# A change to a kernel

A Trainium2 kernel in raw Bass. Each change is traced through the code before it is run; then its result is given, and at the end why.

## The inputs

From the reference program:

~~~python
kernel_name = 'mk_flamingo_gated_d1_seqx_r8_75d11d'
~~~

The reference program's inputs, by name, type and shape:

~~~text
x: float32 [4, 512, 128]
ctx_1024: float32 [4, 77, 128]
mask_BxS2_bk0: bool [4, 77]
g_xattn: float32 [1]
g_ffn: float32 [1]
L0_xattn_W_Q: float32 [128, 128]
L0_xattn_b_Q: float32 [128]
L0_xattn_W_K: float32 [128, 128]
L0_xattn_b_K: float32 [128]
L0_xattn_W_V: float32 [128, 128]
L0_xattn_b_V: float32 [128]
L0_xattn_W_O: float32 [128, 128]
L0_xattn_b_O: float32 [128]
L0_ffn_Wr: float32 [128, 8]
L0_ffn_Wg: float32 [8, 128, 64]
L0_ffn_Wu: float32 [8, 128, 64]
L0_ffn_Wd: float32 [8, 64, 128]
L0_ffn_Sg: float32 [128, 128]
L0_ffn_Su: float32 [128, 128]
L0_ffn_Sd: float32 [128, 128]
L0_ffn_expert_bias: float32 [8]
~~~

## The kernel

This version passes the check below. Parts that the changes do not touch are left out, as marked.

~~~python
from contextlib import ExitStack
import concourse.bass as bass
from concourse import mybir
F32 = mybir.dt.float32
F32R = mybir.dt.float32r
U8 = mybir.dt.uint8
ALU = mybir.AluOpType
ACT = mybir.ActivationFunctionType
AX = mybir.AxisListType
P = 128
B = 4
S = 512
D = 128
NT = S // P
H = 16
DH = D // H
LK = 77
G = 4
HG = H // G
GR = HG * DH
TERMS = 3
KR = TERMS * GR
MR = 2 * HG
GK = HG * LK
HALF = 2 * GK
NC = 5
CH = 2 * NC
GS = 436
E = 8
FE = 64
EC = E * FE // P
FC = EC + 1
EPS = 1e-5
QB = 3
PR = 4
HR = 4
LAG = 2
CHUNKS = CH * B
FFN = FC * B
MAX_RUN = [2, 2, 2, 2, 2, 1, 1]
MAXJ = [(0, 6), (6, 12), (12, 16)]
def chunk_rows(c):
    return min(P, HALF - P * c)
def kx_parts(half, c):
    parts = []
    if P * c < GK:
        parts.append((2 * half, 2 * half * GS + P * c))
    if P * c + chunk_rows(c) > GK:
        parts.append((2 * half + 1, 2 * half * GS + P + P * c))
    return parts
STEP = {
    "ln1_stats": [None, None, 0, 6], "ln1_apply": [None, None, 1, 8],
    "t1": [None, None, 2, 12], "xnt": [None, None, 1, 12], "q": [None, None, 3, 14],
    "qh": [None, None, 2, 12], "ql": [None, None, 4, 14],
    "k": [None, None, 4, 14], "kx": [None, None, 4, 14], "v": [None, 3, 5, 14], "vr": [1, 5, 8, 16],
    "mx": [None, 0, 9, 20], "split_max": [None, 6, 16, 26], "mt": [None, 7, 17, 27],
    "inverse0": [9, 16, 25, 37], "normalise0": [10, 18, 27, 39], "inverse1": [12, 22, 31, None], "normalise1": [14, 24, 33, None],
    "last_normalise": [41, 42],
    "project": [15, 24, 34, 47], "residual": [15, 25, 35, 47], "ln2": [17, 27, 36, 48], "t2": [18, 28, 39, 49],
    "x2h": [17, 27, 38, 49], "x2l": [18, 28, 39, 49], "logits": [19, 29, 41, 50], "sum": [19, 30, 41, 49], "first_pick": [20, 31, 44, 49], "pick": [22, 32, 45, 50],
    "weights": [24, 34, 46, 52], "rt": [27, 35, 48, 54],
    "wo": [0], "bo": [1], "bias": [6],
}
def due(stage, step):
    return [b for b, at in enumerate(STEP[stage]) if at == step]
def max_due(step):
    return [(b, n) for b in range(B) if STEP["mx"][b] is not None and 0 <= step - STEP["mx"][b] < len(MAX_RUN)
            for n in range(sum(MAX_RUN[:step - STEP["mx"][b]]), sum(MAX_RUN[:step - STEP["mx"][b] + 1]))]
def repeats_due(step):
    return [(b, i) for b in range(B) for i in range(3) if STEP["vr"][b] is not None and STEP["vr"][b] + i == step]
def drain_order():
    order = [("k", 0), ("k", 1), ("v", 0)] + [("mx", 0, n) for n in range(3 * NT)] + [("mt", 0)]
    for step in range(CHUNKS + FFN):
# ... lines 74 to 81 left out
DRAIN = {use: n for n, use in enumerate(drain_order())}
def ffn_chunk(n):
    b, k = n // FC, n % FC
    return b, (k - 1) % FC if b < B - 1 else k
def build(nc, x, ctx, mask, mask_t, g_att, g_ffn, w_q, b_q, b_qx, w_k, b_k, w_v, b_v, w_o, b_o,
          w_r, w_g, w_u, w_d, s_g, s_u, s_d, e_bias, out):
    with ExitStack() as stack:
        def sb(name, shape, dt=F32):
            return stack.enter_context(nc.sbuf_tensor(name, shape, dt))
        def ps(name):
            return stack.enter_context(nc.psum_tensor(name, [P, 512], F32))
        def sem(name):
            return stack.enter_context(nc.semaphore(name))
        X = sb("X", [P, B, NT, D])
        XR = sb("XR", [P, B, NT, D])
        CTX = sb("CTX", [LK, B, D])
        MASK8 = sb("MASK8", [LK, B, LK], U8); MASKT = sb("MASKT", [LK, B], U8)
        WQ = sb("WQ", [D, D]); WK = sb("WK", [D, D]); WV = sb("WV", [D, D]); WO = sb("WO", [D, D])
        BQ = sb("BQ", [D, 1]); BV = sb("BV", [D, 1]); BO = sb("BO", [P, D])
        BK = sb("BK", [KR, G]); BQX = sb("BQX", [KR, G])
        GATES = sb("GATES", [P, 2]); TG = sb("TG", [P, 2])
        WR = sb("WR", [D, E]); EB = sb("EB", [P, E])
        WGU = sb("WGU", [D, 2, FC * P])
        WD = sb("WD", [P, FC, D])
        ID = sb("ID", [P, P])
        NEG_HALF = sb("NEG_HALF", [P, NT]); EULER = sb("EULER", [P, NT])
        RANK = sb("RANK", [P, E])
        WKX = sb("WKX", [D, G, TERMS, GR])
        WOG = sb("WOG", [D, D])
        BVB = sb("BVB", [D, P])
        BIAS = sb("BIAS", [P, D])
        SEL = sb("SEL", [LK, 3, LK], F32R)
        BD = sb("BD", [P, NC, H // 2, DH])
        MK = sb("MK", [KR, HG])
        MI = sb("MI", [P, HG])
        MIH = sb("MIH", [2 * H, H])
        SELE0 = sb("SELE0", [2 * E, E])
        SELE = sb("SELE", [2 * E, E, FE], F32R)
        WGUH = sb("WGUH", [D, 2, FC * P], F32R); WGUL = sb("WGUL", [D, 2, FC * P], F32R)
        WRX = sb("WRX", [D, 2, E], F32R)
        WDG = sb("WDG", [P, FC, D])
        INV = sb("INV", [LK, B, LK]); RV = sb("RV", [LK, B])
        NV = sb("NV", [LK, B]); NV1 = sb("NV1", [LK, B]); RNV = sb("RNV", [LK, B])
        VC = sb("VC", [LK, B]); ALLM = sb("ALLM", [LK, B]); VE = sb("VE", [LK, B])
        AI = sb("AI", [LK, B, 2, LK])
        CT = sb("CT", [D, B, 2, LK])
        ST1 = sb("ST1", [P, B, NT, 6]); MV1 = sb("MV1", [P, B, NT, 2])
        VE1 = sb("VE1", [P, B, NT]); RS1 = sb("RS1", [P, B, NT])
        XN = sb("XN", [P, 2, NT, D]); XNT = sb("XNT", [D, 2, S])
        QH = sb("QH", [D, 2, S], F32R); QL = sb("QL", [D, 2, S], F32R)
        QX = sb("QX", [KR + MR, QB, G, S], F32R)
        KF = sb("KF", [KR, 2, G, LK]); KS = sb("KS", [KR, 2, G, LK], F32R)
        KX = sb("KX", [KR + MR, QB, G * GS], F32R)
        VF = sb("VF", [LK, 2, 2, D // 2])
        VRH = sb("VRH", [LK, 2, 4, D // 2], F32R); VRL = sb("VRL", [LK, 2, 2, D // 2], F32R)
        VBD = sb("VBD", [P, QB, NC, 2, P])
        MX = sb("MX", [P, B, NT, H])
        MHL = sb("MHL", [P, B, NT, G, 2, HG], F32R)
        MT = sb("MT", [2 * H, 2, S], F32R)
        PROB = sb("PROB", [P, PR, S])
        LD = sb("LD", [P, S]); RD = sb("RD", [P, S])
        AT = sb("AT", [D, S])
# ... lines 144 to 147 left out
        WQX = PROB[:, 0, 0:TERMS * D].rearrange("p (g j r) -> p g j r", g=G, j=TERMS)
        IND = X2L[0:2 * H].rearrange("p b s -> p (b s)")[:, S:S + H * LK]
        LG = sb("LG", [P, B, NT, E]); LG2 = sb("LG2", [P, B, NT, E])
        EQ = sb("EQ", [P, B, 2, NT, E]); CA = sb("CA", [P, B, 2, NT, E]); OH = sb("OH", [P, B, 2, NT, E])
        M12 = sb("M12", [P, B, 2, NT]); RK = sb("RK", [P, B, 2, NT])
        DM = sb("DM", [P, B, NT]); EX = sb("EX", [P, B, NT]); SM = sb("SM", [P, B, NT])
        W1 = sb("W1", [P, B, NT]); W2 = sb("W2", [P, B, NT])
        RA = sb("RA", [P, B, NT, E]); RB = sb("RB", [P, B, NT, E]); RW = sb("RW", [P, B, NT, E])
        RHL = sb("RHL", [P, B, NT, 2, E], F32R)
        RWT = sb("RWT", [2 * E, B, S], F32R)
        AR = sb("AR", [P, 2, S])
        SL, HID, OUT = XNT, PROB, XN
        dring = [ps("dring0"), ps("dring1")]
        sring = [ps("sring0"), ps("sring1")]
        acc = [ps("acc0"), ps("acc1")]
        pre = ps("pre")
        post = ps("post")
        rw_bank, y_bank = acc[0], [pre, acc[1]]
        d_x = [sem(f"d_x{b}") for b in range(B)]
        d_mask = sem("d_mask"); d_ctx = sem("d_ctx"); d_att = sem("d_att"); d_ffn = sem("d_ffn")
        d_wq = sem("d_wq"); d_wk = sem("d_wk"); d_wv = sem("d_wv"); d_gate = sem("d_gate"); d_bq = sem("d_bq"); d_bq1 = sem("d_bq1")
        d_bk = sem("d_bk")
        d_q = [sem(f"d_q{b}") for b in range(B)]
        d_m = [sem(f"d_m{b}") for b in range(B)]
        d_out = [sem(f"d_out{b}") for b in range(B)]
        pool_step = sem("pool_step")
        const_ready = sem("const_ready")
        xb_ready = sem("xb_ready"); rs1_ready = sem("rs1_ready"); rs2_ready = sem("rs2_ready")
        ex_ready = sem("ex_ready"); wffn_ready = sem("wffn_ready")
        dve = sem("dve")
        prep = sem("prep")
        var1_ready = sem("var1_ready"); xn_ready = sem("xn_ready"); ql_ready = sem("ql_ready")
        ct_ready = sem("ct_ready"); ks_ready = sem("ks_ready"); vr_ready = sem("vr_ready")
        mhl_ready = sem("mhl_ready")
        bias_ready = sem("bias_ready")
        drained = sem("drained")
        at_ready = sem("at_ready"); x1_ready = sem("x1_ready"); var2_ready = sem("var2_ready")
        xn2_ready = sem("xn2_ready"); x2l_ready = sem("x2l_ready"); lg_ready = sem("lg_ready")
        dm_ready = sem("dm_ready"); rhl_ready = sem("rhl_ready")
        ar_ready = sem("ar_ready"); out_ready = sem("out_ready")
        wqx_ready = sem("wqx_ready"); q0h_ready = sem("q0h_ready"); q0l_ready = sem("q0l_ready")
        ct_done = sem("ct_done"); q0_done = sem("q0_done")
        tanh_ready = sem("tanh_ready"); ind_ready = sem("ind_ready")
        xnt_ready = sem("xnt_ready"); qh_ready = sem("qh_ready"); kx_ready = sem("kx_ready")
        exp_ready = sem("exp_ready"); ln_ready = sem("ln_ready"); rd_ready = sem("rd_ready")
        x2h_ready = sem("x2h_ready"); silu_ready = sem("silu_ready")
        filled = sem("filled")
        t1_done = sem("t1_done"); q_done = sem("q_done"); bo_done = sem("bo_done")
        s_done = sem("s_done"); pv_done = sem("pv_done");
        o_done = sem("o_done"); t2_done = sem("t2_done"); lg_done = sem("lg_done");
        gate_done = sem("gate_done"); rw_done = sem("rw_done"); y_chunk = sem("y_chunk"); y_done = sem("y_done")
        last_hidden = sem("last_hidden")
        PREP_MK, PREP_MI, PREP_MIH, PREP_SELE0, PREP_SEL, PREP_SELE, PREP_AI, PREP_AI2, PREP_WO, PREP_BVB = range(1, 11)
        CONST_ID, CONST_PAD, CONST_BD, CONST_RANK = 1, 2, 4, 5
        Q0_BANK = [sring[0], sring[1], acc[0], acc[1]]
        block = stack.enter_context(nc.Block())
        def tok(ap, b):
            return ap.rearrange("b (p t) d -> b p t d", t=NT)[b]
        def col(ap):
            return ap.rearrange("(p o) -> p o", o=1)
        def on_all(ap, n):
            return ap.rearrange("(o k) -> o k", o=1).to_broadcast([n, ap.shape[0]])
        @block.sync
        def _(sp):
            sp.dma_start(X[:, 0], tok(x, 0)).then_inc(d_x[0], 16)
            sp.dma_start(MASK8[:], mask.rearrange("(o b) k -> o b k", o=1).to_broadcast([LK, B, LK])).then_inc(d_mask, 16)
            sp.dma_start(MASKT[:], mask_t).then_inc(d_mask, 16)
            sp.dma_start(CTX[:], ctx.rearrange("b k d -> k b d")).then_inc(d_ctx, 16)
            sp.dma_start(X[:, 1], tok(x, 1)).then_inc(d_x[1], 16)
            sp.dma_start(WV[:], w_v).then_inc(d_wv, 16)
            sp.dma_start(BQ[:], col(b_q)).then_inc(d_bq1, 16)
            sp.dma_start(X[:, 2], tok(x, 2)).then_inc(d_x[2], 16)
            sp.dma_start(X[:, 3], tok(x, 3)).then_inc(d_x[3], 16)
            def send_q(b):
                if b >= QB:
                    sp.wait_ge(s_done, CH * (b - QB + 1))
                sp.wait_ge(qh_ready, b)
                for term, src in enumerate((QH, QH, QL)):
                    if src is QL:
                        sp.wait_ge(ql_ready, b)
                    for g in range(G):
                        rows = slice(GR * g, GR * g + GR)
                        sp.dma_start(QX[GR * term:GR * term + GR, b % QB, g, :].bitcast(F32),
                                     src[rows, b % 2, :].bitcast(F32)).then_inc(d_q[b], 16)
            def send_max(b):
                if b >= QB:
                    sp.wait_ge(s_done, CH * (b - QB + 1))
                sp.wait_ge(drained, DRAIN[("mt", b)] + 1)
                for g in range(G):
                    sp.dma_start(QX[KR:KR + MR, b % QB, g, :].bitcast(F32),
                                 MT[MR * g:MR * g + MR, b % 2, :].bitcast(F32)).then_inc(d_m[b], 16)
            sp.dma_start(WGU[:, 0, 0:EC * P].rearrange("d (e f) -> d e f", e=E), w_g.rearrange("e d f -> d e f")).then_inc(d_ffn, 16)
            sp.dma_start(WGU[:, 1, 0:EC * P].rearrange("d (e f) -> d e f", e=E), w_u.rearrange("e d f -> d e f")).then_inc(d_ffn, 16)
            sp.dma_start(WGU[:, 0, EC * P:], s_g).then_inc(d_ffn, 16)
            sp.dma_start(WGU[:, 1, EC * P:], s_u).then_inc(d_ffn, 16)
            sp.dma_start(WD[:, 0:EC, :], w_d.rearrange("(c e) f d -> (e f) c d", c=EC)).then_inc(d_ffn, 16)
            sp.dma_start(WD[:, EC, :], s_d).then_inc(d_ffn, 16)
            sp.dma_start(WR[:], w_r).then_inc(d_ffn, 16)
            send_q(1)
            for now in range(CHUNKS):
                for b in due("q", now):
                    send_q(b)
                for b in due("mt", now):
                    send_max(b)
            for b in range(B - 1):
                sp.wait_ge(out_ready, b + 1)
                sp.dma_start(tok(out, b), OUT[:, b % 2]).then_inc(d_out[b], 16)
            for half in range(2):
                tiles = slice(NT // 2 * half, NT // 2 * (half + 1))
                sp.wait_ge(out_ready, B + half)
                sp.dma_start(tok(out, B - 1)[:, tiles], OUT[:, (B - 1) % 2, tiles]).then_inc(d_out[B - 1], 16)
            for b in range(B):
                sp.wait_ge(d_out[b], 32 if b == B - 1 else 16)
        @block.gpsimd
        def _(pool):
            steps = [0]
            def step(ins):
                steps[0] += 1
                ins.then_inc(pool_step, 1)
                pool.wait_ge(pool_step, steps[0])
# ... lines 268 to 274 left out
            def rstd(mv, ve, rs, b, ready):
                step(pool.tensor_scalar(ve[:, b], mv[:, b, :, 1], EPS, None, ALU.add))
                pool.tensor_tensor(rs[:, b], ve[:, b], NEG_HALF[:], ALU.pow).then_inc(ready, 1)
# ... lines 278 to 288 left out
            pool.dma_start(GATES[:, 0:1], on_all(g_att, P)).then_inc(d_gate, 16)
            pool.dma_start(GATES[:, 1:2], on_all(g_ffn, P)).then_inc(d_gate, 16)
            pool.dma_start(WO[:], w_o).then_inc(d_att, 16)
            pool.dma_start(BV[:], col(b_v)).then_inc(d_att, 16)
            pool.dma_start(BO[:], on_all(b_o, P)).then_inc(d_att, 16)
            pool.dma_start(EB[:], on_all(e_bias, P)).then_inc(d_att, 16)
            for e in range(E):
                last = pool.memset(RANK[:, e:e + 1], float(E - e))
                if e < E - 1:
                    step(last)
            last.then_inc(const_ready, 1)
            def residual_bias(b):
                pool.wait_ge(d_x[b], 16)
                pool.wait_ge(bias_ready, 1)
                pool.tensor_tensor(XR[:, b], X[:, b], BIAS[:].unsqueeze(1).to_broadcast([P, NT, D]), ALU.add).then_inc(xb_ready, 1)
            pool.wait_ge(d_ffn, 16 * 7)
            pool.tensor_copy(WGUH[:], WGU[:]).then_inc(wffn_ready, 1)
            pool.tensor_copy(WRX[:, 0], WR[:]).then_inc(wffn_ready, 1)
            pool.wait_ge(wffn_ready, 2)
            pool.tensor_tensor(WRX[:, 1], WR[:], WRX[:, 0].bitcast(F32), ALU.subtract).then_inc(wffn_ready, 1)
            pool.tensor_tensor(WGUL[:], WGU[:], WGUH[:].bitcast(F32), ALU.subtract).then_inc(wffn_ready, 1)
            pool.wait_ge(tanh_ready, 1)
            pool.tensor_scalar(WDG[:], WD[:], TG[:, 1:2], None, ALU.mult).then_inc(wffn_ready, 1)
            pool.wait_ge(var1_ready, 3)
            rstd(MV1, VE1, RS1, 2, rs1_ready)
            pool.wait_ge(var1_ready, 4)
            rstd(MV1, VE1, RS1, 3, rs1_ready)
            residual_bias(0)
            for now in range(CHUNKS + FFN):
                for b in due("project", now):
                    if b + 1 < B:
                        residual_bias(b + 1)
                for b in due("residual", now):
                    pool.wait_ge(var2_ready, b + 1)
                    rstd(MV2, VE2, RS2, b, rs2_ready)
                for b in due("pick", now):
                    pool.wait_ge(dm_ready, b + 1)
                    pool.tensor_tensor(EX[:, b], EULER[:], DM[:, b], ALU.pow).then_inc(ex_ready, 1)
        @block.scalar
        def _(act):
            nc.scalar.preload_act_table_set("natural_log_exp_and_others")
            act.dma_start(WQ[:], w_q).then_inc(d_wq, 16)
            act.dma_start(WK[:], w_k).then_inc(d_wk, 16)
            for term in range(TERMS):
                act.dma_start(BQX[GR * term:GR * term + GR, :], b_qx).then_inc(d_bq, 16)
            def repeated(wx, w):
                return act.activation(wx, w[:].rearrange("p (g r) -> p g r", g=G).unsqueeze(2).to_broadcast([D, G, TERMS, GR]), ACT.Copy)
# ... lines 336 to 339 left out
            def xnt(b):
                act.wait_ge(t1_done, b + 1)
                if b == 2:
                    act.wait_ge(q0_done, G)
                if b == 3:
                    act.wait_ge(q_done, 1)
                act.activation(XNT[:, b % 2], pre[:], ACT.Copy).then_inc(xnt_ready, 1)
            def qh(b):
                act.wait_ge(q_done, b)
                if b >= 3:
                    act.wait_ge(d_q[b - 2], 16 * TERMS * G)
                act.activation(QH[:, b % 2], pre[:], ACT.Identity, bias=BQ[:]).then_inc(qh_ready, 1)
            def first_context(pair):
                act.wait_ge(ct_done, pair + 1)
                act.activation(CT[:, 2 * pair:2 * pair + 2].rearrange("p b a k -> p (b a k)"), post[:, 0:4 * LK], ACT.Copy).then_inc(ct_ready, 1)
            def first_queries(g):
                act.wait_ge(q0_done, g + 1)
                act.activation(QX[0:KR, 0, g], Q0_BANK[g][0:KR, :], ACT.Identity, bias=BQX[:, g:g + 1]).then_inc(q0h_ready, 1)
            def indicator(s):
                act.activation(KX[KR:KR + MR, s].rearrange("p (g c) -> p g c", g=G)[:, :, 0:GK]
                               .rearrange("p g (h k) -> p g h k", h=HG),
                               MI[KR:KR + MR, :].unsqueeze(1).unsqueeze(3).to_broadcast([MR, G, HG, LK]),
                               ACT.Copy).then_inc(ind_ready, 1)
            def kx(b, heads=range(HG)):
                act.wait_ge(ks_ready, b + 1)
                if b >= QB:
                    act.wait_ge(s_done, CH * (b - QB + 1))
                for h in heads:
                    act.activation(KX[0:KR, b % QB].rearrange("p (g c) -> p g c", g=G)[:, :, LK * h:LK * h + LK],
                                   KS[:, b % 2].bitcast(F32), ACT.Copy, scale=MK[:, h:h + 1]).then_inc(kx_ready, 1)
            def exp(n):
                rows = chunk_rows(n % NC)
                act.wait_ge(s_done, n + 1)
                if n >= PR:
                    act.wait_ge(pv_done, n - PR + 1)
                act.activation(PROB[0:rows, n % PR], sring[n % 2][0:rows, :], ACT.Exp, scale=DH ** -0.5).then_inc(exp_ready, 1)
            def inverse(b, half):
                n = 2 * b + half
                num, den = (slice(0, 64), slice(64, P)) if half == 0 else (slice(64, P), slice(0, 64))
                act.wait_ge(pv_done, NC * (n + 1))
                act.activation(LD[num], acc[n % 2][den, :], ACT.Ln).then_inc(ln_ready, 1)
                act.wait_ge(ln_ready, n + 1)
                if n >= 2:
                    act.wait_ge(at_ready, n - 1)
                act.activation(RD[num], LD[num], ACT.Exp, scale=-1.0).then_inc(rd_ready, 1)
            def x2h(b):
                act.wait_ge(t2_done, b + 1)
                act.activation(X2H[:, b], post[:], ACT.Copy).then_inc(x2h_ready, 1)
# ... lines 388 to 408 left out
            def silu(n):
                act.wait_ge(gate_done, n + 1)
                if n >= 2:
                    act.wait_ge(drained, DRAIN[("up", n - 2)] + 1)
                act.activation(SL[:, n % 2], sring[n % 2][:], ACT.Silu).then_inc(silu_ready, 1)
# ... lines 414 to 431 left out
        def _(v):
            steps = [0]
            def step(ins):
                steps[0] += 1
                ins.then_inc(dve, 1)
                v.wait_ge(dve, steps[0])
            def mark(ins):
                steps[0] += 1
                ins.then_inc(dve, 1)
                return steps[0]
# ... lines 442 to 450 left out
            def ln1_stats(b):
                v.wait_ge(d_x[b], 16)
                stats(X, ST1, MV1, b, var1_ready)
            def ln1_apply(b):
                v.wait_ge(rs1_ready, b + 1)
                if b >= 2:
                    v.wait_ge(t1_done, b - 1)
                for t in range(NT):
                    v.tensor_scalar(XN[:, b % 2, t], X[:, b, t], MV1[:, b, t, 0:1], RS1[:, b, t:t + 1],
                                    ALU.subtract, ALU.mult).then_inc(xn_ready, 1)
            def ql(b):
                v.wait_ge(q_done, b)
                v.wait_ge(qh_ready, b)
                if b >= 3:
                    v.wait_ge(d_q[b - 2], 16 * TERMS * G)
                v.scalar_tensor_tensor(QL[:, b % 2], pre[:], BQ[:], QH[:, b % 2].bitcast(F32), ALU.add, ALU.subtract).then_inc(ql_ready, 1)
            def first_queries(g):
                lo = slice(2 * GR, KR)
                v.wait_ge(q0h_ready, g + 1)
                v.scalar_tensor_tensor(QX[lo, 0, g], Q0_BANK[g][lo, :], BQX[lo, g:g + 1], QX[lo, 0, g].bitcast(F32),
                                       ALU.add, ALU.subtract).then_inc(q0l_ready, 1)
            def full(use):
                v.wait_ge(filled, DRAIN[use] + 1)
                return dring[DRAIN[use] % 2]
# ... lines 475 to 502 left out
            def maximum(b, n):
                bank = full(("mx", b, n))
                h0, h1 = MAXJ[n % 3]
                v.tensor_reduce(MX[:, b, n // 3, h0:h1], bank[:, 0:(h1 - h0) * LK].rearrange("p (h k) -> p h k", k=LK), AX.X, ALU.max).then_inc(drained, 1)
            def split_max(b):
                v.wait_ge(drained, DRAIN[("mx", b, 3 * NT - 1)] + 1)
                mx = MX[:, b].rearrange("p t (g r) -> p (t g) r", g=G)
                hl = MHL[:, b].rearrange("p t g m r -> p (t g) m r")
                step(v.tensor_scalar(hl[:, :, 0, :], mx, -1.0, None, ALU.mult))
                v.scalar_tensor_tensor(hl[:, :, 1, :], mx, -1.0, hl[:, :, 0, :].bitcast(F32), ALU.mult, ALU.subtract).then_inc(mhl_ready, 1)
            def max_rows(b):
                bank = full(("mt", b))
                if b == 2:
                    v.wait_ge(s_done, CH)
                if b == 3:
                    v.wait_ge(d_m[1], 16 * G)
                v.tensor_copy(MT[:, b % 2], bank[0:2 * H, :]).then_inc(drained, 1)
            def normalise(b, half):
                n = 2 * b + half
                num = slice(0, 64) if half == 0 else slice(64, P)
                v.wait_ge(rd_ready, n + 1)
                if b >= 1:
                    v.wait_ge(o_done, b)
                v.tensor_tensor(AT[num], acc[n % 2][num, :], RD[num], ALU.mult).then_inc(at_ready, 1)
# ... lines 527 to 538 left out
            def residual(b):
                v.wait_ge(o_done, b + 1)
                v.wait_ge(xb_ready, b + 1)
                v.tensor_tensor(XR[:, b].rearrange("p t d -> p (t d)"), post[:], XR[:, b].rearrange("p t d -> p (t d)"), ALU.add).then_inc(x1_ready, 1)
                v.wait_ge(x1_ready, b + 1)
                stats(XR, ST2, MV2, b, var2_ready)
            def ln2_apply(b):
                v.wait_ge(rs2_ready, b + 1)
                if b >= 1:
                    v.wait_ge(t2_done, b)
                for t in range(NT):
                    v.tensor_scalar(XN2[:, t], XR[:, b, t], MV2[:, b, t, 0:1], RS2[:, b, t:t + 1],
                                    ALU.subtract, ALU.mult).then_inc(xn2_ready, 1)
            def x2l(b):
                v.wait_ge(x2h_ready, b + 1)
                v.tensor_tensor(X2L[:, b], post[:], X2H[:, b].bitcast(F32), ALU.subtract).then_inc(x2l_ready, 1)
            def over_experts(a):
                return a.unsqueeze(2).to_broadcast([P, NT, E])
            def over_tiles(a):
                return a.unsqueeze(1).to_broadcast([P, NT, E])
            def pick(b, k, logits):
                step(v.tensor_reduce(M12[:, b, k], logits, AX.X, ALU.max))
                step(v.tensor_tensor(EQ[:, b, k], logits, over_experts(M12[:, b, k]), ALU.is_equal))
                step(v.tensor_tensor(CA[:, b, k], EQ[:, b, k], over_tiles(RANK[:]), ALU.mult))
                step(v.tensor_reduce(RK[:, b, k], CA[:, b, k], AX.X, ALU.max))
                step(v.tensor_tensor(OH[:, b, k], over_tiles(RANK[:]), over_experts(RK[:, b, k]), ALU.is_equal))
            def logit_sum(b):
                v.wait_ge(lg_done, b + 1)
                v.tensor_reduce(LG2[:, b], post[:, 0:NT * 2 * E].rearrange("p (t m e) -> p t e m", t=NT, m=2), AX.X, ALU.add).then_inc(lg_ready, 1)
            def first_pick(b):
                v.wait_ge(lg_ready, b + 1)
                v.wait_ge(const_ready, CONST_RANK)
                step(v.tensor_tensor(LG[:, b], LG2[:, b], over_tiles(EB[:]), ALU.add))
                pick(b, 0, LG[:, b])
                step(v.scalar_tensor_tensor(LG2[:, b], OH[:, b, 0], -3.0e38, LG[:, b], ALU.mult, ALU.add))
            def second_pick(b):
                pick(b, 1, LG2[:, b])
                v.tensor_tensor(DM[:, b], M12[:, b, 1], M12[:, b, 0], ALU.subtract).then_inc(dm_ready, 1)
            def route_weights(b):
                v.wait_ge(ex_ready, b + 1)
                step(v.tensor_scalar(SM[:, b], EX[:, b], 1.0, None, ALU.add))
                step(v.reciprocal(W1[:, b], SM[:, b]))
                step(v.tensor_tensor(W2[:, b], EX[:, b], W1[:, b], ALU.mult))
                mark(v.tensor_tensor(RA[:, b], OH[:, b, 0], over_experts(W1[:, b]), ALU.mult))
                step(v.tensor_tensor(RB[:, b], OH[:, b, 1], over_experts(W2[:, b]), ALU.mult))
                step(v.tensor_tensor(RW[:, b], RA[:, b], RB[:, b], ALU.add))
                step(v.tensor_copy(RHL[:, b, :, 0], RW[:, b]))
                v.tensor_tensor(RHL[:, b, :, 1], RW[:, b], RHL[:, b, :, 0].bitcast(F32), ALU.subtract).then_inc(rhl_ready, 1)
            def finish_rows(b):
                v.wait_ge(y_done, b + 1)
                if b >= 2:
                    v.wait_ge(d_out[b - 2], 16)
                bank = y_bank[b % 2]
                v.tensor_tensor(OUT[:, b % 2].rearrange("p t d -> p (t d)"), bank[:], XR[:, b].rearrange("p t d -> p (t d)"), ALU.add).then_inc(out_ready, 1)
            v.wait_ge(const_ready, CONST_ID)
            v.tensor_reduce(MK[:], ID[0:KR, 0:KR].rearrange("p (j h d) -> p h j d", j=TERMS, h=HG), AX.XY, ALU.add).then_inc(prep, 1)
            v.tensor_reduce(MI[KR:KR + MR], ID[KR:KR + MR, KR:KR + MR].rearrange("p (j h) -> p h j", h=HG), AX.X, ALU.add).then_inc(prep, 1)
            v.tensor_reduce(MIH[:].rearrange("p (g h) -> p g h", g=G), ID[0:2 * H, 0:2 * H].rearrange("p (g j h) -> p g h j", g=G, j=2), AX.X, ALU.add).then_inc(prep, 1)
            v.tensor_reduce(SELE0[:], ID[0:2 * E, 0:2 * E].rearrange("p (j e) -> p e j", j=2), AX.X, ALU.add).then_inc(prep, 1)
            v.tensor_copy(SEL[:], ID[0:LK, 0:LK].unsqueeze(1).to_broadcast([LK, 3, LK])).then_inc(prep, 1)
            v.wait_ge(prep, PREP_SELE0)
            v.tensor_copy(SELE[:], SELE0[:].unsqueeze(2).to_broadcast([2 * E, E, FE])).then_inc(prep, 1)
            ln1_stats(0)
            v.wait_ge(d_mask, 32)
            mark(v.tensor_scalar(VC[:], MASKT[:], -1.0, 1.0, ALU.mult, ALU.add))
            step(v.tensor_copy(INV[:], MASK8[:]))
            step(v.tensor_reduce(NV[:], INV[:], AX.X, ALU.add))
            step(v.tensor_scalar(NV1[:], NV[:], -1.0, float(LK), ALU.mult, ALU.add))
# ... lines 607 to 613 left out
            def mixing(b0, b1):
# ... lines 615 to 617 left out
                for b in range(b0, b1):
                    last = v.scalar_tensor_tensor(AI[:, b, 0], INV[:, b], RV[:, b:b + 1], AI[:, b, 0], ALU.mult, ALU.add)
                    if b < b1 - 1:
                        mark(last)
                last.then_inc(prep, 1)
            mixing(0, 2)
            ln1_stats(1)
# ... lines 625 to 641 left out
            def hidden(n):
                b, c = ffn_chunk(n)
                bank = full(("up", n))
                if n < HR:
                    v.wait_ge(pv_done, CHUNKS - HR + n + 1)
                elif (n - HR) % FC < FC - 1:
                    v.wait_ge(y_chunk, (n - HR) - (n - HR) // FC + 1)
                else:
                    v.wait_ge(y_done, (n - HR) // FC + 1)
                v.wait_ge(silu_ready, n + 1)
                if n == FFN - 1:
                    for at in (slice(0, S // 2), slice(S // 2, S)):
                        v.tensor_tensor(HID[:, n % HR, at], SL[:, n % 2, at], bank[:, at], ALU.mult).then_inc(last_hidden, 1)
                elif c == FC - 1:
                    v.tensor_tensor(HID[:, n % HR], SL[:, n % 2], bank[:], ALU.mult).then_inc(drained, 1)
                else:
                    v.wait_ge(rw_done, EC * b + c + 1)
                    v.tensor_tensor(AR[:, n % 2], SL[:, n % 2], rw_bank[:], ALU.mult).then_inc(ar_ready, 1)
                    v.wait_ge(ar_ready, EC * b + c + 1)
                    v.tensor_tensor(HID[:, n % HR], AR[:, n % 2], bank[:], ALU.mult).then_inc(drained, 1)
            for now in range(CHUNKS + FFN):
                if now >= CHUNKS:
                    hidden(now - CHUNKS)
                for half in range(2):
                    for b in due(f"normalise{half}", now):
                        normalise(b, half)
                for part in due("last_normalise", now):
                    last_normalise(part)
                for b, n in max_due(now):
# ... lines 671 to 675 left out
                for _ in due("wo", now):
                    v.wait_ge(tanh_ready, 1)
                    v.wait_ge(d_att, 64)
                    v.tensor_scalar(WOG[:], WO[:], TG[:, 0:1], None, ALU.mult).then_inc(prep, 1)
                    v.tensor_copy(BVB[:], BV[:].to_broadcast([D, P])).then_inc(prep, 1)
                for _ in due("bias", now):
                    v.wait_ge(bo_done, 1)
                    v.scalar_tensor_tensor(BIAS[:], BO[:], TG[:, 0:1], post[:, 0:D], ALU.mult, ALU.add).then_inc(bias_ready, 1)
                for b in due("mt", now):
                    max_rows(b)
# ... lines 686 to 703 left out
                for b in due("first_pick", now):
                    first_pick(b)
                for b in due("pick", now):
                    second_pick(b)
                for b in due("weights", now):
                    route_weights(b)
                for b in due("rt", now):
                    v.tensor_copy(RWT[:, b], full(("rt", b))[0:2 * E, :]).then_inc(drained, 1)
                if now > CHUNKS + FC and (now - CHUNKS) % FC == LAG:
                    finish_rows((now - CHUNKS) // FC - 1)
            v.wait_ge(d_out[B - 3], 16)
            for half in range(2):
                v.wait_ge(y_done, B + half)
                tiles = slice(NT // 2 * half, NT // 2 * (half + 1))
                v.tensor_tensor(OUT[:, (B - 1) % 2, tiles], (y_bank[(B - 1) % 2], post)[half][:].rearrange("p (t d) -> p t d", t=NT)[:, tiles],
                                XR[:, B - 1, tiles], ALU.add).then_inc(out_ready, 1)
        @block.tensor
        def _(pe):
            def drained_bank(use):
                n = DRAIN[use]
                if n >= 2:
                    pe.wait_ge(drained, n - 1)
                return dring[n % 2]
            def t1(b):
                pe.wait_ge(xn_ready, NT * (b + 1))
                if b == 1:
                    pe.wait_ge(xnt_ready, 1)
# ... lines 731 to 736 left out
            def q(b):
                pe.wait_ge(xnt_ready, b + 1)
                pe.matmul(pre[:], WQ[:], XNT[:, b % 2], start=True, stop=True).then_inc(q_done, 1)
            def context(pair):
                if pair > 0:
                    pe.wait_ge(ct_ready, pair)
                for b in (2 * pair, 2 * pair + 1):
                    at = 2 * LK * (b - 2 * pair)
                    last = pe.matmul(post[:, at:at + 2 * LK], CTX[:, b], AI[:, b].rearrange("p a k -> p (a k)"), start=True, stop=True)
                last.then_inc(ct_done, 1)
            def first_queries(g):
                pe.matmul(Q0_BANK[g][0:KR, :], WQX[:, g].rearrange("p j r -> p (j r)"), XNT[:, 0], start=True, stop=True).then_inc(q0_done, 1)
            def keys_k(b):
                bank = drained_bank(("k", b))
                pe.wait_ge(ct_ready, b // 2 + 1)
                for g in range(G):
                    last = pe.matmul(bank[0:KR, LK * g:LK * g + LK], WKX[:, g].rearrange("p a r -> p (a r)"), CT[:, b, 0],
                                     start=True, stop=True)
                last.then_inc(filled, 1)
            def keys_v(b):
                bank = drained_bank(("v", b))
                pe.matmul(bank[0:LK, 0:D], CT[:, b, 1], WV[:], start=True, stop=True).then_inc(filled, 1)
# ... lines 759 to 781 left out
            def max_rows(b):
                bank = drained_bank(("mt", b))
                pe.wait_ge(mhl_ready, b + 1)
                for t in range(NT):
                    last = pe.transpose(bank[0:2 * H, P * t:P * t + P], MHL[:, b, t].rearrange("p g m r -> p (g m r)").bitcast(F32), ID[:])
                last.then_inc(filled, 1)
            def scores(n):
# ... lines 789 to 798 left out
                if b == 0:
                    at = half * HALF + P * c
                    last = pe.matmul(sring[n % 2][0:rows, :], IND[:, at:at + rows], MT[:, 0], start=False, stop=True)
                last.then_inc(s_done, 1)
            def weigh(n):
                b, i = n // CH, n % CH
                half, c = i // NC, i % NC
                rows = chunk_rows(c)
                if c == 0 and 2 * b + half >= 2:
                    pe.wait_ge(at_ready, 2 * b + half - 1)
                pe.wait_ge(exp_ready, n + 1)
                last = pe.matmul(acc[(2 * b + half) % 2][:], VBD[0:rows, b % QB, c, half], PROB[0:rows, n % PR],
                                 start=(c == 0), stop=(c == NC - 1))
                last.then_inc(pv_done, 1)
            def project(b):
                pe.wait_ge(at_ready, 2 * b + 2)
                pe.wait_ge(*((lg_ready, b) if b >= 1 else (bias_ready, 1)))
                for t in range(NT):
                    last = pe.matmul(post[:, D * t:D * t + D], AT[:, P * t:P * t + P], WOG[:], start=True, stop=True)
                last.then_inc(o_done, 1)
            def t2(b):
                pe.wait_ge(xn2_ready, NT * (b + 1))
                for t in range(NT):
                    last = pe.transpose(post[:, P * t:P * t + P], XN2[:, t], ID[:])
                last.then_inc(t2_done, 1)
            def logits(b):
                pe.wait_ge(x2l_ready, b + 1)
                if b == 0:
                    pe.wait_ge(wffn_ready, 3)
                for t in range(NT):
                    toks = slice(P * t, P * t + P)
                    at = 2 * E * t
                    pe.matmul(post[:, at:at + 2 * E], X2H[:, b, toks], WRX[:].rearrange("d m e -> d (m e)"), start=True, stop=False)
                    last = pe.matmul(post[:, at:at + E], X2L[:, b, toks], WRX[:, 0], start=False, stop=True)
                last.then_inc(lg_done, 1)
            def routing_rows(b):
                pe.wait_ge(rhl_ready, b + 1)
                bank = drained_bank(("rt", b))
                for t in range(NT):
                    last = pe.transpose(bank[0:2 * E, P * t:P * t + P], RHL[:, b, t].rearrange("p m e -> p (m e)").bitcast(F32), ID[:])
                last.then_inc(filled, 1)
            def split_product(bank, w, c, b, done):
                at = slice(P * c, P * c + P)
                for k, (wt, xt) in enumerate(((WGUH, X2H), (WGUH, X2L), (WGUL, X2H))):
                    last = pe.matmul(bank[:], wt[:, w, at], xt[:, b], start=(k == 0), stop=(k == 2))
                last.then_inc(done, 1)
            def gate_up(n):
                b, c = ffn_chunk(n)
                if n < 2:
                    pe.wait_ge(exp_ready, CH * B - 1 + n)
                else:
                    pe.wait_ge(silu_ready, n - 1)
                split_product(sring[n % 2], 0, c, b, gate_done)
                split_product(drained_bank(("up", n)), 1, c, b, filled)
                if c < EC:
                    m = EC * b + c
                    if m >= 1:
                        pe.wait_ge(ar_ready, m)
                    else:
                        pe.wait_ge(at_ready, 2 * B - 1)
                    pe.wait_ge(drained, DRAIN[("rt", b)] + 1)
                    pe.matmul(rw_bank[:], SELE[:, 2 * c:2 * c + 2].rearrange("p e f -> p (e f)"), RWT[:, b], start=True, stop=True).then_inc(rw_done, 1)
            def down(n):
                b, k = n // FC, n % FC
                b, c = ffn_chunk(n)
                bank = y_bank[b % 2]
                if n < FFN - 1:
                    pe.wait_ge(drained, DRAIN[("up", n)] + 1)
                if k == 0 and b == 0:
                    pe.wait_ge(wffn_ready, 5)
                if k == 0 and b == 1:
                    pe.wait_ge(at_ready, 2 * B)
                if k == 0 and b == B - 1:
                    pe.wait_ge(lg_ready, B)
                first, final = ((0,), (NT - 1,)) if b < B - 1 else ((0, NT // 2), (NT // 2 - 1, NT - 1))
                if k == 0 and b >= 2:
                    pe.wait_ge(out_ready, b - 1)
                for t in range(NT):
                    if n == FFN - 1 and t % (NT // 2) == 0:
                        pe.wait_ge(last_hidden, t // (NT // 2) + 1)
                    if b == B - 1 and t == NT // 2:
                        bank = post
                    last = pe.matmul(bank[:, D * t:D * t + D], HID[:, n % HR, P * t:P * t + P], WDG[:, c],
                                     start=(k == 0 and t in first), stop=(k == FC - 1 and t in final), skip_group_check=True)
                    if n == FFN - 1 and t == NT // 2 - 1:
                        last.then_inc(y_done, 1)
                last.then_inc(y_done if k == FC - 1 else y_chunk, 1)
            pe.wait_ge(const_ready, CONST_ID)
            t1(0)
            pe.wait_ge(d_ctx, 16)
            pe.wait_ge(prep, PREP_AI)
            context(0)
            pe.wait_ge(wqx_ready, 1)
# ... lines 892 to 956 left out
def kernel(**inputs):
# ... lines 958 to 966 left out
    for name in names:
# ... lines 968 to 975 left out
        for i, a in enumerate(views):
            arrays[f"in{i}_{name}"] = a
            args.append(nc.dram_tensor(f"in{i}_{name}", a.shape, mybir.dt.from_np(a.dtype), kind="ExternalInput").ap())
    result = nc.dram_tensor("out_0", (B, S, D), F32, kind="ExternalOutput").ap()
# ... lines 980 to 982 left out
~~~

## The check

Each version is built for the chip and then run in the instruction-level simulator with its race detector on. The run must end, and the outputs must be finite and agree with the reference within bounds. A version can fail by a data race, a semaphore race, a deadlock, NaN or inf, wrong values, a read of memory that it has not written, or a refusal by the build. The simulator fills memory that was never written with NaN and refuses most reads of bytes that still belong to an earlier tile. The race detector takes semaphore waits and drains, with what follows from them, as order. Queue order serves between TensorE's matmuls and transposes, except in the row-tile case below; on another engine it does not order a compute instruction's write after an earlier compute instruction's read, whatever the distance. It also counts as data races, when nothing orders them, two engines on one PSUM bank and 32-partition quadrant, reads included; two matmuls from different row tiles of one tiling mode into one bank and quadrant; and two Pool instructions in which different Q7 cores both read or both write the same 16 partitions, the cores being counted from each operand's start partition. A wait on an engine's compute instruction covers its earlier compute instructions. Most reads of SBUF or PSUM bytes last written under another tensor's name are refused, padding included.

## Change 1, to the kernel above

~~~diff
--- before.py
+++ after.py
@@ -35,6 +35,7 @@
 PR = 4
 HR = 4
 LAG = 2
+RWC = 12
 CHUNKS = CH * B
 FFN = FC * B
 MAX_RUN = [2, 2, 2, 2, 2, 1, 1]
@@ -56,9 +57,9 @@
     "mx": [None, 0, 9, 20], "split_max": [None, 6, 16, 26], "mt": [None, 7, 17, 27],
     "inverse0": [9, 16, 25, 37], "normalise0": [10, 18, 27, 39], "inverse1": [12, 22, 31, None], "normalise1": [14, 24, 33, None],
     "last_normalise": [41, 42],
-    "project": [15, 24, 34, 47], "residual": [15, 25, 35, 47], "ln2": [17, 27, 36, 48], "t2": [18, 28, 39, 49],
-    "x2h": [17, 27, 38, 49], "x2l": [18, 28, 39, 49], "logits": [19, 29, 41, 50], "sum": [19, 30, 41, 49], "first_pick": [20, 31, 44, 49], "pick": [22, 32, 45, 50],
-    "weights": [24, 34, 46, 52], "rt": [27, 35, 48, 54],
+    "project": [15, 24, 34, 44], "residual": [15, 25, 35, 44], "ln2": [17, 27, 36, 45], "t2": [18, 28, 39, 46],
+    "x2h": [17, 27, 38, 46], "x2l": [18, 28, 39, 46], "logits": [19, 29, 41, 47], "sum": [19, 30, 41, 47], "first_pick": [20, 31, 42, 48], "pick": [22, 32, 43, 48],
+    "weights": [24, 34, 44, 49], "rt": [27, 35, 45, 50],
     "wo": [0], "bo": [1], "bias": [6],
 }
 def due(stage, step):
@@ -115,8 +116,6 @@
         MK = sb("MK", [KR, HG])
         MI = sb("MI", [P, HG])
         MIH = sb("MIH", [2 * H, H])
-        SELE0 = sb("SELE0", [2 * E, E])
-        SELE = sb("SELE", [2 * E, E, FE], F32R)
         WGUH = sb("WGUH", [D, 2, FC * P], F32R); WGUL = sb("WGUL", [D, 2, FC * P], F32R)
         WRX = sb("WRX", [D, 2, E], F32R)
         WDG = sb("WDG", [P, FC, D])
@@ -129,7 +128,7 @@
         VE1 = sb("VE1", [P, B, NT]); RS1 = sb("RS1", [P, B, NT])
         XN = sb("XN", [P, 2, NT, D]); XNT = sb("XNT", [D, 2, S])
         QH = sb("QH", [D, 2, S], F32R); QL = sb("QL", [D, 2, S], F32R)
-        QX = sb("QX", [KR + MR, QB, G, S], F32R)
+        QX = sb("QX", [P, QB, G, S], F32R)
         KF = sb("KF", [KR, 2, G, LK]); KS = sb("KS", [KR, 2, G, LK], F32R)
         KX = sb("KX", [KR + MR, QB, G * GS], F32R)
         VF = sb("VF", [LK, 2, 2, D // 2])
@@ -152,17 +151,19 @@
         M12 = sb("M12", [P, B, 2, NT]); RK = sb("RK", [P, B, 2, NT])
         DM = sb("DM", [P, B, NT]); EX = sb("EX", [P, B, NT]); SM = sb("SM", [P, B, NT])
         W1 = sb("W1", [P, B, NT]); W2 = sb("W2", [P, B, NT])
-        RA = sb("RA", [P, B, NT, E]); RB = sb("RB", [P, B, NT, E]); RW = sb("RW", [P, B, NT, E])
-        RHL = sb("RHL", [P, B, NT, 2, E], F32R)
-        RWT = sb("RWT", [2 * E, B, S], F32R)
+        RA = sb("RA", [P, B, NT, E]); RB = sb("RB", [P, B, NT, E])
+        RWX = sb("RWX", [P, 2, NT, E, RWC])
+        RWT = sb("RWT", [E * RWC, 2, S])
         AR = sb("AR", [P, 2, S])
+        RWB = [X[:].rearrange("p c t d -> p c (t d)")]
+        RWB += [QX[:, slot].bitcast(F32) for slot in (2, 1, 0)]
         SL, HID, OUT = XNT, PROB, XN
         dring = [ps("dring0"), ps("dring1")]
         sring = [ps("sring0"), ps("sring1")]
         acc = [ps("acc0"), ps("acc1")]
         pre = ps("pre")
         post = ps("post")
-        rw_bank, y_bank = acc[0], [pre, acc[1]]
+        y_bank = [pre, acc[1]]
         d_x = [sem(f"d_x{b}") for b in range(B)]
         d_mask = sem("d_mask"); d_ctx = sem("d_ctx"); d_att = sem("d_att"); d_ffn = sem("d_ffn")
         d_wq = sem("d_wq"); d_wk = sem("d_wk"); d_wv = sem("d_wv"); d_gate = sem("d_gate"); d_bq = sem("d_bq"); d_bq1 = sem("d_bq1")
@@ -170,6 +171,7 @@
         d_q = [sem(f"d_q{b}") for b in range(B)]
         d_m = [sem(f"d_m{b}") for b in range(B)]
         d_out = [sem(f"d_out{b}") for b in range(B)]
+        d_rw = [sem(f"d_rw{b}") for b in range(B)]
         pool_step = sem("pool_step")
         const_ready = sem("const_ready")
         xb_ready = sem("xb_ready"); rs1_ready = sem("rs1_ready"); rs2_ready = sem("rs2_ready")
@@ -183,7 +185,7 @@
         drained = sem("drained")
         at_ready = sem("at_ready"); x1_ready = sem("x1_ready"); var2_ready = sem("var2_ready")
         xn2_ready = sem("xn2_ready"); x2l_ready = sem("x2l_ready"); lg_ready = sem("lg_ready")
-        dm_ready = sem("dm_ready"); rhl_ready = sem("rhl_ready")
+        dm_ready = sem("dm_ready"); rw_ready = sem("rw_ready")
         ar_ready = sem("ar_ready"); out_ready = sem("out_ready")
         wqx_ready = sem("wqx_ready"); q0h_ready = sem("q0h_ready"); q0l_ready = sem("q0l_ready")
         ct_done = sem("ct_done"); q0_done = sem("q0_done")
@@ -195,9 +197,9 @@
         t1_done = sem("t1_done"); q_done = sem("q_done"); bo_done = sem("bo_done")
         s_done = sem("s_done"); pv_done = sem("pv_done");
         o_done = sem("o_done"); t2_done = sem("t2_done"); lg_done = sem("lg_done");
-        gate_done = sem("gate_done"); rw_done = sem("rw_done"); y_chunk = sem("y_chunk"); y_done = sem("y_done")
+        gate_done = sem("gate_done"); y_chunk = sem("y_chunk"); y_done = sem("y_done")
         last_hidden = sem("last_hidden")
-        PREP_MK, PREP_MI, PREP_MIH, PREP_SELE0, PREP_SEL, PREP_SELE, PREP_AI, PREP_AI2, PREP_WO, PREP_BVB = range(1, 11)
+        PREP_MK, PREP_MI, PREP_MIH, PREP_SEL, PREP_AI, PREP_AI2, PREP_WO, PREP_BVB = range(1, 9)
         CONST_ID, CONST_PAD, CONST_BD, CONST_RANK = 1, 2, 4, 5
         Q0_BANK = [sring[0], sring[1], acc[0], acc[1]]
         block = stack.enter_context(nc.Block())
@@ -236,6 +238,16 @@
                 for g in range(G):
                     sp.dma_start(QX[KR:KR + MR, b % QB, g, :].bitcast(F32),
                                  MT[MR * g:MR * g + MR, b % 2, :].bitcast(F32)).then_inc(d_m[b], 16)
+            def send_weights(b):
+                if b == 0:
+                    sp.wait_ge(xb_ready, B)
+                    sp.wait_ge(xn_ready, NT * B)
+                else:
+                    sp.wait_ge(s_done, CH * (B - 1 if b == 1 else b if b == 2 else B))
+                sp.wait_ge(drained, DRAIN[("rt", b)] + 1)
+                for e in range(E):
+                    half = slice(FE * (e % 2), FE * (e % 2 + 1))
+                    sp.dma_start(RWB[b][half, e // 2], RWT[RWC * e:RWC * e + 1, b % 2].unsqueeze(1).to_broadcast([1, FE, S])).then_inc(d_rw[b], 16)
             sp.dma_start(WGU[:, 0, 0:EC * P].rearrange("d (e f) -> d e f", e=E), w_g.rearrange("e d f -> d e f")).then_inc(d_ffn, 16)
             sp.dma_start(WGU[:, 1, 0:EC * P].rearrange("d (e f) -> d e f", e=E), w_u.rearrange("e d f -> d e f")).then_inc(d_ffn, 16)
             sp.dma_start(WGU[:, 0, EC * P:], s_g).then_inc(d_ffn, 16)
@@ -244,11 +256,13 @@
             sp.dma_start(WD[:, EC, :], s_d).then_inc(d_ffn, 16)
             sp.dma_start(WR[:], w_r).then_inc(d_ffn, 16)
             send_q(1)
-            for now in range(CHUNKS):
+            for now in range(CHUNKS + FFN):
                 for b in due("q", now):
                     send_q(b)
                 for b in due("mt", now):
                     send_max(b)
+                for b in due("rt", now):
+                    send_weights(b)
             for b in range(B - 1):
                 sp.wait_ge(out_ready, b + 1)
                 sp.dma_start(tok(out, b), OUT[:, b % 2]).then_inc(d_out[b], 16)
@@ -292,6 +306,7 @@
             pool.dma_start(BV[:], col(b_v)).then_inc(d_att, 16)
             pool.dma_start(BO[:], on_all(b_o, P)).then_inc(d_att, 16)
             pool.dma_start(EB[:], on_all(e_bias, P)).then_inc(d_att, 16)
+            step(pool.memset(RWX[:], 0.0))
             for e in range(E):
                 last = pool.memset(RANK[:, e:e + 1], float(E - e))
                 if e < E - 1:
@@ -313,17 +328,28 @@
             rstd(MV1, VE1, RS1, 2, rs1_ready)
             pool.wait_ge(var1_ready, 4)
             rstd(MV1, VE1, RS1, 3, rs1_ready)
-            residual_bias(0)
+            for b in range(B):
+                residual_bias(b)
+            def routed(n):
+                b, c = ffn_chunk(n)
+                if c == FC - 1:
+                    return
+                m = EC * b + c
+                pool.wait_ge(silu_ready, n + 1)
+                if c == 0:
+                    pool.wait_ge(d_rw[b], 16 * E)
+                if n >= 2:
+                    pool.wait_ge(drained, DRAIN[("up", n - 2)] + 1)
+                pool.tensor_tensor(AR[:, n % 2], SL[:, n % 2], RWB[b][:, c], ALU.mult).then_inc(ar_ready, 1)
             for now in range(CHUNKS + FFN):
-                for b in due("project", now):
-                    if b + 1 < B:
-                        residual_bias(b + 1)
                 for b in due("residual", now):
                     pool.wait_ge(var2_ready, b + 1)
                     rstd(MV2, VE2, RS2, b, rs2_ready)
                 for b in due("pick", now):
                     pool.wait_ge(dm_ready, b + 1)
                     pool.tensor_tensor(EX[:, b], EULER[:], DM[:, b], ALU.pow).then_inc(ex_ready, 1)
+                if now >= CHUNKS:
+                    routed(now - CHUNKS)
         @block.scalar
         def _(act):
             nc.scalar.preload_act_table_set("natural_log_exp_and_others")
@@ -581,9 +607,9 @@
                 step(v.tensor_tensor(W2[:, b], EX[:, b], W1[:, b], ALU.mult))
                 mark(v.tensor_tensor(RA[:, b], OH[:, b, 0], over_experts(W1[:, b]), ALU.mult))
                 step(v.tensor_tensor(RB[:, b], OH[:, b, 1], over_experts(W2[:, b]), ALU.mult))
-                step(v.tensor_tensor(RW[:, b], RA[:, b], RB[:, b], ALU.add))
-                step(v.tensor_copy(RHL[:, b, :, 0], RW[:, b]))
-                v.tensor_tensor(RHL[:, b, :, 1], RW[:, b], RHL[:, b, :, 0].bitcast(F32), ALU.subtract).then_inc(rhl_ready, 1)
+                if b >= 2:
+                    v.wait_ge(filled, DRAIN[("rt", b - 2)] + 1)
+                v.tensor_tensor(RWX[:, b % 2, :, :, 0], RA[:, b], RB[:, b], ALU.add).then_inc(rw_ready, 1)
             def finish_rows(b):
                 v.wait_ge(y_done, b + 1)
                 if b >= 2:
@@ -594,10 +620,7 @@
             v.tensor_reduce(MK[:], ID[0:KR, 0:KR].rearrange("p (j h d) -> p h j d", j=TERMS, h=HG), AX.XY, ALU.add).then_inc(prep, 1)
             v.tensor_reduce(MI[KR:KR + MR], ID[KR:KR + MR, KR:KR + MR].rearrange("p (j h) -> p h j", h=HG), AX.X, ALU.add).then_inc(prep, 1)
             v.tensor_reduce(MIH[:].rearrange("p (g h) -> p g h", g=G), ID[0:2 * H, 0:2 * H].rearrange("p (g j h) -> p g h j", g=G, j=2), AX.X, ALU.add).then_inc(prep, 1)
-            v.tensor_reduce(SELE0[:], ID[0:2 * E, 0:2 * E].rearrange("p (j e) -> p e j", j=2), AX.X, ALU.add).then_inc(prep, 1)
             v.tensor_copy(SEL[:], ID[0:LK, 0:LK].unsqueeze(1).to_broadcast([LK, 3, LK])).then_inc(prep, 1)
-            v.wait_ge(prep, PREP_SELE0)
-            v.tensor_copy(SELE[:], SELE0[:].unsqueeze(2).to_broadcast([2 * E, E, FE])).then_inc(prep, 1)
             ln1_stats(0)
             v.wait_ge(d_mask, 32)
             mark(v.tensor_scalar(VC[:], MASKT[:], -1.0, 1.0, ALU.mult, ALU.add))
@@ -655,13 +678,9 @@
                 elif c == FC - 1:
                     v.tensor_tensor(HID[:, n % HR], SL[:, n % 2], bank[:], ALU.mult).then_inc(drained, 1)
                 else:
-                    v.wait_ge(rw_done, EC * b + c + 1)
-                    v.tensor_tensor(AR[:, n % 2], SL[:, n % 2], rw_bank[:], ALU.mult).then_inc(ar_ready, 1)
                     v.wait_ge(ar_ready, EC * b + c + 1)
                     v.tensor_tensor(HID[:, n % HR], AR[:, n % 2], bank[:], ALU.mult).then_inc(drained, 1)
             for now in range(CHUNKS + FFN):
-                if now >= CHUNKS:
-                    hidden(now - CHUNKS)
                 for half in range(2):
                     for b in due(f"normalise{half}", now):
                         normalise(b, half)
@@ -708,7 +727,12 @@
                 for b in due("weights", now):
                     route_weights(b)
                 for b in due("rt", now):
-                    v.tensor_copy(RWT[:, b], full(("rt", b))[0:2 * E, :]).then_inc(drained, 1)
+                    bank = full(("rt", b))
+                    if b >= 2:
+                        v.wait_ge(d_rw[b - 2], 16 * E)
+                    v.tensor_copy(RWT[:, b % 2], bank[0:E * RWC, :]).then_inc(drained, 1)
+                if now >= CHUNKS:
+                    hidden(now - CHUNKS)
                 if now > CHUNKS + FC and (now - CHUNKS) % FC == LAG:
                     finish_rows((now - CHUNKS) // FC - 1)
             v.wait_ge(d_out[B - 3], 16)
@@ -832,10 +856,10 @@
                     last = pe.matmul(post[:, at:at + E], X2L[:, b, toks], WRX[:, 0], start=False, stop=True)
                 last.then_inc(lg_done, 1)
             def routing_rows(b):
-                pe.wait_ge(rhl_ready, b + 1)
+                pe.wait_ge(rw_ready, b + 1)
                 bank = drained_bank(("rt", b))
                 for t in range(NT):
-                    last = pe.transpose(bank[0:2 * E, P * t:P * t + P], RHL[:, b, t].rearrange("p m e -> p (m e)").bitcast(F32), ID[:])
+                    last = pe.transpose(bank[0:E * RWC, P * t:P * t + P], RWX[:, b % 2, t].rearrange("p e r -> p (e r)"), ID[:])
                 last.then_inc(filled, 1)
             def split_product(bank, w, c, b, done):
                 at = slice(P * c, P * c + P)
@@ -850,14 +874,6 @@
                     pe.wait_ge(silu_ready, n - 1)
                 split_product(sring[n % 2], 0, c, b, gate_done)
                 split_product(drained_bank(("up", n)), 1, c, b, filled)
-                if c < EC:
-                    m = EC * b + c
-                    if m >= 1:
-                        pe.wait_ge(ar_ready, m)
-                    else:
-                        pe.wait_ge(at_ready, 2 * B - 1)
-                    pe.wait_ge(drained, DRAIN[("rt", b)] + 1)
-                    pe.matmul(rw_bank[:], SELE[:, 2 * c:2 * c + 2].rearrange("p e f -> p (e f)"), RWT[:, b], start=True, stop=True).then_inc(rw_done, 1)
             def down(n):
                 b, k = n // FC, n % FC
                 b, c = ffn_chunk(n)
~~~

### Trace

1. Diff in order.
 - RWC = 12 is new. Stages project to rt move earlier: rt goes from [27,35,48,54] to [27,35,45,50].
 - SELE0, SELE, RW, RHL and rw_bank go. QX gets 128 partitions. RWX [P,2,4,8,12], RWT [96,2,512], and RWB over X and QX slots 2, 1, 0 arrive.
 - Semaphores d_rw and rw_ready arrive; rhl_ready and rw_done go. PREP values are renumbered.
 - SP: send_weights is new and the step loop runs to 60. Pool: RWX memset, four early residual_bias calls, and routed writing AR.
 - DVE: route_weights writes RWX, rt copies 96 rows, and hidden moves from the start of a step to after rt. PE: the transpose source changes and the rw matmul is removed.

2. Space. The additions are RWX 3072 bytes and RWT 4096. The removals are RWT 8192, SELE 2048, RHL 1024, RW 512 and SELE0 32. QX is the same width per partition. The total shrinks.

3. PREP numbers. The increments left are MK, MI, MIH, SEL, then the two mixings, WO and BVB: 1 to 8, matching range(1, 9). The two removed increments are the two removed names.

4. Does send_weights overwrite live bytes? RWB[0] is X. `wait_ge(xb_ready, B)` covers four residual_bias reads, and `xn_ready, NT * B` = 16 covers the applies and the earlier stats on the same engine. RWB[1] is QX slot 2, last used by batch 2, with s_done 30. RWB[2] is slot 1, batch 1, s_done 20. RWB[3] is slot 0, batch 3, s_done 40. The code gives 30, 20 and 40, so each is covered.

5. Are all RWB bytes written before routed reads them? For e = 0 to 7, half = 0:64 or 64:128 and column e//2 = 0 to 3, which is all 128 partitions by 4. The sources are rows 0, 12, ..., 84 of RWT, and the transpose puts column 12e of RWX there. Each DMA adds 16 and routed waits for 128 at c == 0; nothing partial passes. In two-dimensional terms the destination is [64,512] against a source [1,64,512]; the element counts agree, and whether the builder objects to the extra unit dimension cannot be read here.

6. RWX padding. `step(pool.memset(RWX[:], 0.0))` precedes the RANK memsets, and first_pick waits const_ready 5, so the DVE write follows the memset and the transpose reads no unwritten bytes. Reuse of slot b % 2 waits for filled of rt b-2. RWT reuse waits for d_rw[b-2]. Both are closed.

7. Pool deadlock? residual_bias(0..3) needs bias_ready, made at DVE step 6, and X, which SP loads first. Pool's later work is not needed before then. routed(n) needs silu_ready and d_rw; rows for b=0 go out at SP step 27, after send_max(3) in the same step. The output DMAs now follow send_weights(3), and finish_rows(2) at 57 is the first to need d_out[0]. No cycle appears.

8. AR and banks. GpSimd reads only SBUF (SL, RWB) and never PSUM, which the Trainium skill's PSUM page forbids it. AR moves to Pool; hidden waits ar_ready 4b+c+1. With the rw matmul gone, acc[0] has no FFN user, and acc[1] is still guarded by at_ready 2*B in down.

9. The drain order. `drained` is a plain count: `DRAIN[use]` gives both the bank (n % 2) and the value, and PE refills use n after `wait_ge(drained, n - 1)`. This is only right if the DVE drains in exactly the DRAIN order. drain_order's body is left out and is not in the diff. Can the passing code fix its order? Before, the only FFN-phase rt was b=3 at step 54, where the DVE did hidden(14) then rt 3, then hidden(15) at step 55. Had DRAIN listed rt 3 = j and up 14 = j+1, the first drain (up 14) would bring the count to j+1, and PE's up 15 (use j+2, bank j % 2) would pass its wait while the rt copy still read that bank. Had it put rt 3 after up 15, the rt drain would release bank (j+1) % 2 with hidden(15) unread. The passing kernel therefore implies up(s-40), then rt due at s, then up(s-39).

10. Now the changed DVE loop. The rt copy runs first, then `hidden(now - CHUNKS)`. Step 40 has no rt. Step 44 drains up 4. At step 45 rt 2 is due and n = 5. With up 5 = j, rt 2 = j+1, up 6 = j+2, the count on entry is j. The DVE waits filled j+2, copies bank (j+1) % 2 and raises drained to j+1. Only then does hidden(5) read bank j % 2.

11. Is the refill held back by something else? PE's gate_up(6) waits silu_ready 5 for sring[0], and drained_bank(("up", 6)) waits drained >= j+1, which the rt copy alone meets. It writes bank j % 2. hidden(5) reads the same bank with no wait of PE's on it: chunk 5 is the shared one (k=0, c=4), it takes `v.wait_ge(silu_ready, 6)` and multiplies from bank. Nothing printed orders that read before the write. The Trainium skill's PSUM page also counts a TensorE write against a VectorE read in one bank and quadrant as a collision.

12. Further effects. silu(7) waits drained DRAIN[up 5]+1 = j+1 and may overwrite SL[:, 1] under hidden(5). Step 50 repeats it with rt 3 and up 10. Does the swap hang instead? send_weights(2) needs j+2, which hidden(5) supplies; c = 4 there, so it needs no ar_ready. Likewise n = 10 is c = 4. All counts are reached. The increments of drained come from one engine in order, so the count itself is not ambiguous.

13. Could rt before up be the unseen order, making the new code right? Step 9 rules that out unless an unseen PE wait covered the old step 54. down(14), the printed wait naming up 14, would have to come before gate_up(15), against LAG = 2. The PE loop is left out, so some doubt stays.

14. Weighing. The buffer reuse through RWB, the padding and the Pool hand-over hold. The moved hidden call breaks agreement with DRAIN at steps 45 and 50, and the bank refill and silu(7) then have no ordering with hidden(5). The forecast is a data race on the dring bank or SL around step 45. A builder objection to the broadcast DMA, or a compatible unseen order, is the lesser possibility.

Verdict before the run: it fails with a data race (chance of passing: 27 in 100).

### Result

The version failed with a data race.

~~~text
PsumBankConflict: PSUM bank conflict (core 0): PE WRITE(dring1) and the earlier DVE READ(dring1) both use PSUM bank 1, partitions 0-31, and nothing orders them: the earlier instruction is DVE instruction #315 and engine PE is only synchronized with DVE instructions through #314.
Prior Instruction I-1224 : DVE TensorTensor wait:S[silu_ready]>=6 out=[dt.float32@PROB_set+512:[[2048, 128], [1, 512]]] in=[dt.float32@XNT_set+512:[[1024, 128], [1, 512]], dt.float32@dring1_set:[[512, 128], [1, 512]]] op=AluOpType.mult  update:S[drained]++1
Current Instruction I-2010 :  PE Matmult wait:S[drained]>=80 out=[dt.float32@dring1_set:[[512, 128], [1, 512]]] in=[dt.float32r@X2H_set+512:[[2048, 128], [1, 512]], dt.float32r@WGUH_set+640:[[1280, 128], [1, 128]]] start_tensor_calc=True stop_tensor_calc=False tile_size=(128, 128) tile_position=(0, 0) 
~~~

## Trying a fix

Steps 9 to 11 found it: DVE #314 is the rt 2 copy, whose increment makes PE's `drained>=80`; #315 is `hidden(5)`, still reading dring1 when up 6 refills it. The repair must drain up before rt, at steps 45 and 50, while keeping `hidden` after the picks.

~~~diff
--- before.py
+++ after.py
@@ -727,4 +727,6 @@
                 for b in due("weights", now):
                     route_weights(b)
+                if now >= CHUNKS:
+                    hidden(now - CHUNKS)
                 for b in due("rt", now):
                     bank = full(("rt", b))
@@ -732,6 +734,4 @@
                         v.wait_ge(d_rw[b - 2], 16 * E)
                     v.tensor_copy(RWT[:, b % 2], bank[0:E * RWC, :]).then_inc(drained, 1)
-                if now >= CHUNKS:
-                    hidden(now - CHUNKS)
                 if now > CHUNKS + FC and (now - CHUNKS) % FC == LAG:
                     finish_rows((now - CHUNKS) // FC - 1)
~~~

Count 80 now comes from `hidden(5)`, so refill, `down(5)` and `silu(7)` follow its reads; step 50 is mended alike. Moving `hidden` to the step's start would deadlock: at step 43 it needs `ar_ready` 3, while Pool's `routed(3)` stands behind `dm_ready` 3 from `second_pick(2)`. Here `hidden` stays behind `second_pick` and `residual`. No count or space changes. The main risk is a hidden second fault after step 45, as PE's loop is unprinted. Chance of passing: 86 in 100.

The patched version passed the check.

The run confirms that the patched version passes the check; it was not run on a chip. The patch cures the fault by restoring the drain order at steps 45 and 50, adds no wait, and gives up only the rt copy's place ahead of `hidden`. The order inside `drain_order` is inferred, though the message bears it out. The deadlock forecast for `hidden` at the step's start follows from printed lines, but no run tested it.

## Why change 1 failed

`drained` is a plain count, so it releases the right bank only if the DVE drains in DRAIN order; the rule comes from `pe.wait_ge(drained, n - 1)` with `dring[n % 2]`. Before the change, `hidden` stood at the start of each step, ahead of any rt copy.

A chip could be harmed too, if the refill overlaps the read in `hidden(5)` or comes before it. The Trainium skill's PSUM page says that a TensorE write at the same time as a VectorE read in one bank and quadrant raises an error and mostly gives wrong reads.

The trace in hindsight. The forecast was right, and steps 9 to 11 decided it.

Step 9 has a false sentence, "the only FFN-phase rt was b=3 at step 54". With CHUNKS = 40, the old list `"rt": [27, 35, 48, 54]` also puts rt 2 at step 48, beside `hidden(8)`. The inference stands.

Steps 9 and 13 rest on the left-out `drain_order`, and step 13 also guesses at the PE loop. The message bears out up 5 before rt 2. The patched version's pass settles step 5's doubt about the extra unit dimension.

The further faults of step 12 (`silu(7)`, step 50) come from the same swap and are absent from the patched version.

To carry over. When a change moves a consumer that increments a shared count, and that count releases ring banks by number, check that the consumers still run in the numbered order at each step where two are due, or that another wait orders each refill after the read of its bank.
